# A change to a kernel

A Trainium2 kernel in Tile. Each change is traced through the code before it is run; then its result is given, and at the end why.

## The inputs

From the reference program:

~~~python
kernel_name = 'mk_perceiver_d1_seqx_r4_3a2d67'
~~~

The reference program's inputs, by name, type and shape:

~~~text
x: float32 [64, 64, 256]
ctx_1024: float32 [64, 256, 256]
L0_xattn_Wq: float32 [256, 256]
L0_xattn_bq: float32 [256]
L0_xattn_Wk: float32 [256, 256]
L0_xattn_bk: float32 [256]
L0_xattn_Wv: float32 [256, 256]
L0_xattn_bv: float32 [256]
L0_xattn_Wo: float32 [256, 256]
L0_xattn_bo: float32 [256]
L0_attn_w_qkv: float32 [256, 768]
L0_attn_b_qkv: float32 [768]
L0_attn_w_out: float32 [256, 256]
L0_attn_b_out: float32 [256]
L0_ffn_w_gate: float32 [1024, 256]
L0_ffn_w_up: float32 [1024, 256]
L0_ffn_w_down: float32 [256, 1024]
~~~

## The kernel

This version passes the check below. Lines that stand in the diff are not repeated here, as marked.

~~~python
# ... lines 1 to 3 stand in the diff
from concourse import mybir
from concourse._compat import with_exitstack
F32 = mybir.dt.float32
BF16 = mybir.dt.bfloat16
AF = mybir.ActivationFunctionType
ALU = mybir.AluOpType
AX = mybir.AxisListType
PSUM = bass.MemoryType.PSUM
P = 128
D = 256
H = 16
E = D // H
KC = D // P
NJ = P // (2 * E)
B = 64
# ... lines 19 to 28 stand in the diff
NEG = -3.0e38
EPS = 1e-5
@with_exitstack
def tile_perceiver(ctx: ExitStack, tc: tile.TileContext, a: dict, out: bass.AP):
    nc = tc.nc
    order = ctx.enter_context(ExitStack())
    const = ctx.enter_context(tc.tile_pool(name="const", bufs=1))
    io = ctx.enter_context(tc.tile_pool(name="io", bufs=3))
    act = ctx.enter_context(tc.tile_pool(name="act", bufs=2))
    att = ctx.enter_context(tc.tile_pool(name="att", bufs=2))
    small = ctx.enter_context(tc.tile_pool(name="small", bufs=4))
    ps_sc = ctx.enter_context(tc.tile_pool(name="ps_sc", bufs=1, space=PSUM))
    ps_mm = ctx.enter_context(tc.tile_pool(name="ps_mm", bufs=4, space=PSUM))
    def mm_tile(name, dtype=F32):
        return ps_mm.tile([P, 512 if dtype == F32 else 1024], dtype, tag="mm", name=name)
    def constant(name, dtype=F32, eng=None):
        src = a[name]
        t = const.tile(list(src.shape), dtype, name=name)
# ... lines 47 to 54 stand in the diff
        nc.sync.dma_start(t, a["ctx"][bp])
        return t
    cTs = {0: load_ctx(0)}
    wT = {n: constant("w" + n, eng=nc.sync) for n in "kv"}
    bkc = constant("bk_c")
    xs = {0: load_x(0)}
    ident = constant("ident")
    wT["q"] = constant("wq", eng=nc.sync)
    par = constant("par")
    qpar = constant("qpar")
    bqc, bqkc = constant("bq_c"), constant("bqk_c")
    bqc, bqkc = constant("bq_c"), constant("bqk_c")
    sel = constant("sel", BF16)
    cTs[1] = load_ctx(1)
    wT["o"] = constant("wo", eng=nc.sync)
    causal = constant("causal")
    bvc, bv2c = constant("bv_c"), constant("bv2_c")
    brow = att.tile([P, 2, D], F32, tag="PT", name="brow")
    for i, name in enumerate(("bo_r", "bo2_r")):
        nc.scalar.dma_start(brow[:, i, :], a[name])
    xs[1] = load_x(1)
    wqkv = constant("wqkv", eng=nc.sync)
    wout = constant("wout", eng=nc.sync)
    ident16 = const.tile([P, P], BF16, name="ident16")
# ... lines 79 to 85 stand in the diff
    def query_bias(col, name):
        t = const.tile([P, KC, 2], F32, name=name)
        for hg in range(KC):
            nc.vector.tensor_scalar(t[:, hg, :], qpar, col[:, hg:hg + 1], None, ALU.mult)
        return t
    bqm, bqm2 = query_bias(bqc, "bqm"), query_bias(bqkc, "bqm2")
    def out_bias(w, vcol, brow, name):
        rep = att.tile([P, KC, P], F32, tag="PS", name=f"rep_{name}")
        nc.vector.tensor_copy(rep, vcol.unsqueeze(2).to_broadcast([P, KC, P]))
        pm = mm_tile(f"ob_{name}")
        for kc in range(KC):
            nc.tensor.matmul(pm[:, 0:D], rep[:, kc, :], w[:, kc, :], start=(kc == 0),
                             stop=(kc == KC - 1))
        t = const.tile([P, D], F32, name=name)
        nc.vector.tensor_tensor(t, pm[:, 0:D], brow, ALU.add)
        return t
    msl = []
    for i in range(2):
# ... lines 104 to 157 stand in the diff
        return pm
    def queries(w, bias, xnT, name, qm, hg):
        pm = features(w, hg * P, xnT, f"q_{name}_{hg}")
        for h in range(2):
            nc.scalar.activation(qm[:, hg, :, h, :], pm.rearrange("p (b q) -> p b q", q=T),
                                 AF.Identity, bias=bias[:, hg, h:h + 1], scale=qpar[:, h:h + 1])
    def keys(w, c0, bias, src, name, kT, hg):
        pm = features(w, c0 + hg * P, src, f"k_{name}_{hg}")
# ... lines 166 to 177 stand in the diff
            nc.tensor.matmul(pm[:, 0:D], yT[:, kc, i * P:(i + 1) * P], w[:, kc, :], start=(kc == 0),
# ... lines 179 to 189 stand in the diff
                nc.tensor.matmul(sc[:, j, hg * S:(hg + 1) * S],
                                 qm[r, hg, b, :, :].rearrange("p h q -> p (h q)"),
                                 kT[r, hg, k0:k0 + S], start=True, stop=True)
        nm = small.tile([P, NJ, KC], F32, tag="nm", name=f"nm_{n}")
        nc.vector.tensor_reduce(nm, sc.rearrange("p j (c s) -> p j c s", s=S), AX.X, ALU.max,
                                negate=True)
        ms = msl[n % 2]
        nc.vector.tensor_copy(ms[:, :, 0:KC], nm)
        nc.vector.tensor_tensor(nm, nm, ms[:, :, 0:KC], ALU.subtract)
        nc.vector.tensor_copy(ms[:, :, KC:2 * KC], nm)
        nc.vector.tensor_tensor(ms[:, :, 2 * KC:3 * KC], nm, ms[:, :, KC:2 * KC], ALU.subtract)
        return ms
    def max_rows(n, ms):
        pt = mm_tile(f"mtp_{n}", BF16)
        nc.tensor.transpose(pt[:, 0:P], ms.rearrange("p j s -> p (j s)"), ident16)
        mT = small.tile([P, P], BF16, tag="mT", name=f"mT_{n}", bufs=2)
# ... lines 206 to 212 stand in the diff
                r = slice(2 * E * j, 2 * E * (j + 1))
                nc.tensor.matmul(sc[:, j, hg * S:(hg + 1) * S], sel[r, hg, :],
                                 mT[r, :].unsqueeze(1).to_broadcast([2 * E, SC, P]),
                                 start=True, stop=False, skip_group_check=True)
            for c in range(SC):
                for j in range(NJ):
                    r = slice(2 * E * j, 2 * E * (j + 1))
                    o = hg * S + c * P
                    nc.tensor.matmul(sc[:, j, o:o + P], kT[r, hg, k0 + c * P:k0 + (c + 1) * P],
                                     qm[r, hg, b, :, :].rearrange("p h q -> p (h q)"),
                                     start=False, stop=True, skip_group_check=True)
        pT = att.tile([P, NJ, KC, SC, P], F32, tag="PT", name=f"PT_{n}")
        pS = att.tile([P, NJ, KC, P], F32, tag="PS", name=f"PS_{n}")
        for j in range(0, NJ, 2):
            nc.scalar.activation(pT[:, j:j + 2].rearrange("p j c k n -> p j (c k n)"), sc[:, j:j + 2, :],
                                 AF.Exp)
            nc.gpsimd.tensor_tensor(pS[:, j:j + 2], pT[:, j:j + 2, :, 0, :], pT[:, j:j + 2, :, 1, :],
                                    ALU.add)
        return pT, pS
    def cross_av(n, pT, pS, v, yT):
        av = mm_tile(f"av_{n}")
        for hg in range(KC):
            for c in range(SC):
                for j in range(NJ):
                    d0 = hg * P + 2 * E * j
                    nc.tensor.matmul(av[2 * E * j:2 * E * (j + 1), hg * P:(hg + 1) * P],
                                     v[:, (n % 2) * SC + c, d0:d0 + 2 * E], pT[:, j, hg, c, :],
                                     start=(c == 0), stop=(c == SC - 1))
        for hg in range(KC):
            for j in range(NJ):
                nc.tensor.matmul(av[2 * E * j:2 * E * (j + 1), D + hg * P:D + (hg + 1) * P],
                                 ones[:, 0:2 * E], pS[:, j, hg, :], start=True, stop=True)
        a4 = av.rearrange("p (c h q) -> p c h q", h=2, q=T)
        t = small.tile([P, 2 * KC, T], F32, tag="keep", name=f"keep_{n}", bufs=2)
        nc.scalar.activation(t, a4[:, :, 0, :], AF.Copy, scale=par[:, 0:1])
        leave(1, lambda: cross_out(n, a4, t, yT))
# ... lines 249 to 264 stand in the diff
            d["y"] = ln_rstd(d["mv"], nm)
        def norm():
            d["xn"] = ln_apply(xg, d["mv"], d["y"], nm)
        def turn(kc):
            if not kc:
                d["xnT"] = act.tile([P, KC, NT], F32, tag="xnT", name=f"xnT_{nm}")
            transposed(d["xn"], nm, d["xnT"], kc)
        def query(hg):
            if not hg:
                d["qm"] = act.tile([P, KC, G, 2, T], F32, tag="sqm", name=f"sqm_{g}", bufs=1)
            queries(wqkv, bqm2, d["xnT"], nm, d["qm"], hg)
        def key(hg):
            if not hg:
                d["kT"] = act.tile([P, KC, NT], F32, tag="skT", name=f"skT_{g}", bufs=1)
            keys(wqkv, D, bqkc[:, KC + hg:KC + hg + 1], d["xnT"], nm, d["kT"], hg)
        def value(i0):
            if not i0:
                d["v"] = act.tile([P, NI, D], F32, tag="sv", name=f"sv_{g}", bufs=1)
            values(wqkv, 2 * D, d["xnT"], nm, d["v"], i0)
        def scores(hg, j0):
            scs = [mm_tile(f"ssc_{g}_{hg}_{j0 + i}") for i in range(2)]
            for b in range(G):
                for h in range(2):
                    for i in range(2):
                        r = slice(2 * E * (j0 + i), 2 * E * (j0 + i + 1))
                        nc.tensor.matmul(scs[i][h * T:(h + 1) * T, b * T:(b + 1) * T],
                                         d["qm"][r, hg, b, h, :], d["kT"][r, hg, b * T:(b + 1) * T],
                                         start=True, stop=True)
            for i in range(2):
                leave(0, lambda i=i: masked(hg, j0 + i, scs[i]))
# ... lines 295 to 301 stand in the diff
            nc.gpsimd.tensor_tensor(t, t, mx.unsqueeze(2).to_broadcast([P, G, T]), ALU.subtract)
        def exps(hg, j0):
            for j in (j0, j0 + 1):
                nc.scalar.activation(s[hg, j], s[hg, j], AF.Exp)
        def normalise(hg, j0):
            for j in (j0, j0 + 1):
                leave(1, lambda j=j: divided(hg, j))
        def divided(hg, j):
            t = s[hg, j]
            tot = small.tile([P, G], F32, tag="stot", name=f"stot_{nm}_{hg}_{j}")
            nc.vector.reduce_sum(tot, t, axis=AX.X)
            nc.vector.reciprocal(tot, tot)
            nc.gpsimd.tensor_tensor(t, t, tot.unsqueeze(2).to_broadcast([P, G, T]), ALU.mult)
        def transpose(hg, j0):
            for j in (j0, j0 + 1):
                t = s.pop((hg, j))
                pt = mm_tile(f"stp_{g}_{hg}_{j}")
                for bp in range(G // 2):
                    nc.tensor.transpose(pt[:, bp * P:(bp + 1) * P],
                                        t[:, 2 * bp:2 * bp + 2, :].rearrange("p b k -> p (b k)"),
# ... lines 322 to 328 stand in the diff
            av = [mm_tile(f"sav_{g}_{hg}_{bl}") for bl in range(2)]
            for bp in range(G // 2):
                for bl in range(2):
                    r = slice(bl * T, (bl + 1) * T)
                    for j in range(NJ):
                        d0 = hg * P + 2 * E * j
                        nc.tensor.matmul(av[bl][2 * E * j:2 * E * (j + 1), bp * P:(bp + 1) * P],
# ... lines 336 to 342 stand in the diff
        def keep(hg, bl, a4, t):
            y4 = d["yT"][:, hg, :].rearrange("p (bp bl q) -> p bp bl q", bl=2, q=T)
            nc.vector.scalar_tensor_tensor(y4[:, :, bl, :], a4[:, :, 1, :], par[:, 1:2], t, ALU.mult,
# ... lines 346 to 369 stand in the diff
        nc.vector.tensor_reduce(amax, src, AX.X, ALU.max, apply_absolute_value=True)
        nc.vector.tensor_scalar(amax, amax, EPS, None, ALU.max)
        scale = small.tile([P, k], F32, tag=f"qscale{k}", name=f"qscale_{name}")
        nc.vector.reciprocal(scale, amax)
        nc.vector.tensor_scalar(scale, scale, 127.0, None, ALU.mult)
        unit = small.tile([P, k], F32, tag=f"qunit{k}", name=f"qunit_{name}")
        nc.vector.tensor_scalar(unit, amax, 1.0 / 127.0, None, ALU.mult)
# ... lines 377 to 382 stand in the diff
            d["y"] = ln_rstd(d["mv"], nm)
        def norm():
            d["xn"] = ln_apply(xg, d["mv"], d["y"], nm)
        def row_scales():
            leave(0, scale_rows)
        def scale_rows():
            scale, unit = row_scale(d["xn"], f"x{g}")
            u = d["u"] = small.tile([P, 2, NI], F32, tag="units", name=f"units_{g}", bufs=2)
            nc.vector.tensor_scalar(u[:, 0, :], unit, g_unit, None, ALU.mult)
            nc.vector.tensor_scalar(u[:, 1, :], unit, u_unit, None, ALU.mult)
            for i in range(NI):
                nc.vector.tensor_scalar(d["xn"][:, i, :], d["xn"][:, i, :], scale[:, i:i + 1], MAGIC,
                                        ALU.mult, ALU.add)
        def round_rows():
            d["q"] = act.tile([P, NI, D], BF16, tag="q", name=f"q_{nm}", bufs=1)
            nc.vector.tensor_scalar(d["q"], d["xn"], MAGIC, 127.0, ALU.subtract, ALU.min)
        def turn_rows():
            pt = mm_tile(f"qtp_{nm}", BF16)
            for i in range(NI):
                for kc in range(KC):
# ... lines 403 to 409 stand in the diff
                for kc in range(KC):
                    nc.tensor.matmul(pm, d["qT"][:, i, kc, :], w[:, kc, n0:n0 + 512],
                                     start=(kc == 0), stop=(kc == KC - 1))
            if not n0:
                h[i] = act.tile([P, 1, FF], F32, tag="h", name=f"h_{nm}_{i}")
            sl = act.tile([P, 512], F32, tag="silu", name=f"silu_{nm}_{i}_{n0}")
            nc.scalar.activation(sl, gate, AF.Silu, scale=d["u"][:, 0, i:i + 1])
            leave(1, lambda: nc.vector.scalar_tensor_tensor(
                h[i][:, 0, n0:n0 + 512], up, d["u"][:, 1, i:i + 1], sl, ALU.mult, ALU.mult))
        def scale_hidden(i):
            scs[i], units[i] = row_scale(h[i], f"h{nm}_{i}")
            nc.vector.tensor_tensor(units[i], units[i], d_unit, ALU.mult)
        def scale_up(i):
            nc.scalar.activation(h[i], h[i], AF.Identity, scale=scs[i], bias=magic)
        def subtract(i):
            hq = hqs[i] = act.tile([P, FF], BF16, tag="hq", name=f"hq_{nm}_{i}", bufs=1)
            nc.vector.tensor_scalar(hq, h[i][:, 0, :], MAGIC, 127.0, ALU.subtract, ALU.min)
        def turn_hidden(i):
            pt = mm_tile(f"hqtp_{nm}_{i}", BF16)
            for k in range(FC):
                nc.tensor.transpose(pt[:, k * P:(k + 1) * P], hqs[i][:, k * P:(k + 1) * P], ident16)
            t = hqs[i] = act.tile([P, FC, P], BF16, tag="hqT", name=f"hqT_{nm}_{i}")
            nc.scalar.copy(t.rearrange("p k n -> p (k n)"), pt)
        def down(i):
            pm = mm_tile(f"down_{nm}_{i}")
            for k in range(FC):
                nc.tensor.matmul(pm[:, 0:D], hqs[i][:, k, :], wd[:, k, :], start=(k == 0),
                                 stop=(k == FC - 1))
            leave(0, lambda: nc.vector.scalar_tensor_tensor(
                xg[:, i, :], pm[:, 0:D], units[i], xg[:, i, :], ALU.mult, ALU.add))
        def first_half(i):
            if i >= 3:
                turn_hidden(i - 3)
            if i >= 2 and i - 2 < NI:
                scale_up(i - 2)
                leave(1, lambda: subtract(i - 2))
            if i < NI:
                gate_up(i, 0)
        def second_half(i):
            if i < NI:
                gate_up(i, 512)
            if i >= 3:
                down(i - 3)
# ... lines 453 to 459 stand in the diff
            steps += [(True, 1, lambda i=i: first_half(i)), (True, 1, lambda i=i: second_half(i))]
        return steps + [(False, 1, store)]
    LEFT = 4
    streams = [[], []]
    count = [1, 1]
    ready = [0, 0]
    place = [0]
    later = []
    owner = [None]
    clock = [0]
    def leave(delay, f):
        later.append((clock[0] + delay, owner[0], f))
    def tick():
        clock[0] += 1
        flush()
    def flush(whose=None):
        go = [e for e in later if whose == "all" or e[0] <= clock[0] or (whose is not None and
                                                                        e[1] == whose)]
        later[:] = [e for e in later if e not in go]
        for _, _, f in go:
            f()
    def run(k):
        flush(k)
        owner[0] = k
        _, _, f = streams[k].pop(0)
        f()
# ... lines 486 to 494 stand in the diff
                run(k)
# ... lines 496 to 508 stand in the diff
        streams[k] += steps
        count[k] = len(steps)
    mvs = {}
# ... lines 512 to 529 stand in the diff
            if g:
                add_bias(xs[g], bo_r, 2 * hg)
            yield
    def project(bp, half):
        if half == 0:
            kTs[bp] = att.tile([P, KC, 2 * S], F32, tag="kT", name=f"kT_{bp}")
        if half < 2:
            keys(wT["k"], 0, bkc[:, half:half + 1], cTs[bp], f"a{bp}", kTs[bp], half)
        if half == 2:
            vs[bp] = att.tile([P, 2 * SC, D], F32, tag="v", name=f"v_{bp}")
        if half >= 2:
            values(wT["v"], 0, cTs[bp], f"a{bp}", vs[bp], 2 * (half - 2))
        if half == 3 and bp + 2 < B // 2:
            cTs[bp + 2] = load_ctx(bp + 2)
    order.enter_context(tc.manual_schedule(engines={
        mybir.EngineType.PE, mybir.EngineType.Activation, mybir.EngineType.DVE,
        mybir.EngineType.Pool}))
    first = prepare(0)
    for _ in range(3):
        next(first)
        flush()
    for half in range(4):
        project(0, half)
    for _ in first:
# ... lines 554 to 610 stand in the diff
    while streams[0]:
        fill()
        flush()
    begin(1, ffn(NG - 1, xs[NG - 1]))
    finish(1)
    order.close()
def _layouts(inputs):
    import ml_dtypes
    import numpy as np
    def f(name):
        return np.asarray(inputs[name], dtype=np.float32)
    def tiles(w):
        return w.reshape(w.shape[0] // P, P, w.shape[1]).transpose(1, 0, 2)
    def column(v):
        return v.reshape(-1, P).T
    def row(v):
        return np.broadcast_to(v, (P, v.shape[0]))
    bqkv = f("L0_attn_b_qkv")
    first = (np.arange(P) // E) % 2 == 0
    par = np.stack([first, ~first], 1).astype(np.float32)
    slot = np.arange(P) % 32
# ... lines 632 to 638 stand in the diff
        "qpar": par * E ** -0.5,
        "sel": np.broadcast_to(sel[:, :, None], (P, KC, P)).astype(ml_dtypes.bfloat16),
        "causal": np.where(np.arange(T)[None, :] <= q[:, None], 0.0, NEG).astype(np.float32),
        "bq_c": column(f("L0_xattn_bq")), "bk_c": column(f("L0_xattn_bk")),
        "bv_c": column(f("L0_xattn_bv")), "bo_r": row(f("L0_xattn_bo")),
        "bqk_c": column(bqkv[:2 * D]), "bv2_c": column(bqkv[2 * D:]),
        "bo2_r": row(f("L0_attn_b_out")),
        "wqkv": tiles(f("L0_attn_w_qkv")), "wout": tiles(f("L0_attn_w_out")),
        "wgate": tiles(f("L0_ffn_w_gate").T), "wup": tiles(f("L0_ffn_w_up").T),
        "wdown": tiles(f("L0_ffn_w_down").T),
    }
    for n in "qkvo":
        r["w" + n] = tiles(f("L0_xattn_W" + n).T)
    return {k: np.ascontiguousarray(v) for k, v in r.items()}
def kernel(**inputs):
    import concourse.bacc as _bacc
    import concourse.tile as _tile
    from concourse import mybir as _mybir
    from concourse.bass_utils import run_bass_kernel_spmd as _run
    nc = _bacc.Bacc("TRN2", target_bir_lowering=False, num_devices=1)
    arrays, args = {}, {}
    for name, arr in _layouts(inputs).items():
# ... lines 661 to 669 stand in the diff
~~~

## The check

Each version is built for the chip and then run in the instruction-level simulator with its race detector on. The run must end, and the outputs must be finite and agree with the reference within bounds. A version can fail by a data race, a semaphore race, a deadlock, NaN or inf, wrong values, a read of memory that it has not written, or a refusal by the build. The simulator fills memory that was never written with NaN and refuses most reads of bytes that still belong to an earlier tile. Tile gives a tile its slot at its first write; tiles of one tag take their slots in the order in which the code first writes them, while other ready work may be reordered; a deadlock over slots is found when the kernel is built.

## Change 1, to the kernel above

~~~diff
--- before.py
+++ after.py
@@ -1,3 +1,4 @@
+import itertools
 from contextlib import ExitStack
 import concourse.bass as bass
 import concourse.tile as tile
@@ -19,10 +20,11 @@
 T = 64
 S = 256
 SC = S // P
-G = 8
-NG = B // G
-NT = G * T
-NI = NT // P
+GB = (4, 4, 8, 8, 8, 8, 8, 6, 6, 4)
+NG = len(GB)
+FIRST = [sum(GB[:g]) for g in range(NG)]
+GROUP = [g for g in range(NG) for _ in range(GB[g])]
+MT = max(GB) * T // P
 FF = 1024
 FC = FF // P
 MAGIC = 12582912.0
@@ -47,8 +49,9 @@
         (eng or nc.scalar).dma_start(t, src)
         return t
     def load_x(g):
-        t = io.tile([P, NI, D], F32, tag="x", name=f"x_{g}", bufs=4)
-        nc.sync.dma_start(t, a["x"][g])
+        i0, ni = FIRST[g] * T // P, GB[g] * T // P
+        t = io.tile([P, ni, D], F32, tag="x", name=f"x_{g}", bufs=5)
+        nc.sync.dma_start(t, a["x"][:, i0:i0 + ni, :])
         return t
     def load_ctx(bp):
         t = io.tile([P, KC, 2 * S], F32, tag="cT", name=f"cT_{bp}", bufs=2)
@@ -79,7 +82,7 @@
     nc.vector.tensor_copy(ident16, ident)
     magic = const.tile([P, 1], F32, name="magic")
     nc.gpsimd.memset(magic, MAGIC)
-    mhalf = const.tile([P, NI], F32, name="mhalf")
+    mhalf = const.tile([P, MT], F32, name="mhalf")
     nc.gpsimd.memset(mhalf, -0.5)
     ones = const.tile([P, P], F32, name="ones")
     nc.gpsimd.memset(ones, 1.0)
@@ -104,54 +107,66 @@
         t = const.tile([P, NJ, 32], BF16, name=f"msl_{i}")
         nc.gpsimd.memset(t, 0.0)
         msl.append(t)
-    def load_quantised(name, ni, no, eng):
-        raw = att.tile([P, ni, no], F32, tag="PT", name=f"wffn_{name}")
-        eng.dma_start(raw, a["w" + name])
-        flat = raw.rearrange("p c d -> p (c d)")
-        part = small.tile([P, 1], F32, tag="wpart", name=f"wpart_{name}")
-        nc.vector.tensor_reduce(part, flat, AX.X, ALU.add, apply_absolute_value=True)
+    weights = {}
+    def quantised(name, ni, no):
+        t = const.tile([P, ni, no], BF16, name=f"wq_{name}")
+        unit = const.tile([P, 1], F32, name=f"unit_{name}")
+        weights[name] = t, unit
+        k = ni // 2
+        raw = [act.tile([P, FF], F32, tag="h", name=f"wffn_{name}_{i}") for i in range(2)]
+        for i in range(2):
+            nc.sync.dma_start(raw[i].rearrange("p (c d) -> p c d", d=no),
+                              a["w" + name][:, i * k:(i + 1) * k, :])
+        yield
+        part = small.tile([P, 2], F32, tag="wpart", name=f"wpart_{name}")
+        for i in range(2):
+            nc.vector.tensor_reduce(part[:, i:i + 1], raw[i], AX.X, ALU.add,
+                                    apply_absolute_value=True)
+        yield
         total = mm_tile(f"wtotal_{name}")
-        nc.tensor.matmul(total[:, 0:1], ones, part, start=True, stop=True)
-        unit = const.tile([P, 1], F32, name=f"unit_{name}")
+        for i in range(2):
+            nc.tensor.matmul(total[:, 0:1], ones, part[:, i:i + 1], start=(i == 0), stop=(i == 1))
         nc.vector.tensor_scalar(unit, total[:, 0:1], 1.0 / (P * ni * no), EPS, ALU.mult, ALU.max)
         scale = small.tile([P, 1], F32, tag="wscale", name=f"wscale_{name}")
         nc.vector.reciprocal(scale, unit)
-        nc.vector.tensor_scalar(flat, flat, scale, MAGIC, ALU.mult, ALU.add)
-        nc.vector.tensor_scalar(flat, flat, MAGIC + 1.0, MAGIC - 1.0, ALU.min, ALU.max)
-        t = const.tile([P, ni, no], BF16, name=f"wq_{name}")
-        nc.gpsimd.tensor_scalar(t.rearrange("p c d -> p (c d)"), flat, MAGIC, None, ALU.subtract)
-        return t, unit
+        for i in range(2):
+            yield
+            nc.vector.tensor_scalar(raw[i], raw[i], scale, MAGIC, ALU.mult, ALU.add)
+            nc.vector.tensor_scalar(raw[i], raw[i], MAGIC + 1.0, MAGIC - 1.0, ALU.min, ALU.max)
+            nc.gpsimd.tensor_scalar(t[:, i * k:(i + 1) * k, :].rearrange("p c d -> p (c d)"), raw[i],
+                                    MAGIC, None, ALU.subtract)
+        yield
     def ln_stats(src, name, mv, tiles):
         for i in tiles:
             st = small.tile([P, 6], F32, tag="st", name=f"st_{name}_{i}")
             nc.vector.bn_stats(st, src[:, i, :])
             nc.vector.bn_aggr(mv[:, i, :], st)
     def ln_rstd(mv, name):
-        var = small.tile([P, NI], F32, tag="var", name=f"var_{name}")
+        var = small.tile([P, mv.shape[1]], F32, tag="var", name=f"var_{name}")
         nc.gpsimd.tensor_scalar(var, mv[:, :, 1], EPS, None, ALU.add)
-        y = small.tile([P, NI], F32, tag="rstd", name=f"rstd_{name}")
-        nc.gpsimd.tensor_tensor(y, var, mhalf, ALU.pow)
-        t = small.tile([P, NI], F32, tag="newton", name=f"newton_{name}")
+        y = small.tile([P, mv.shape[1]], F32, tag="rstd", name=f"rstd_{name}")
+        nc.gpsimd.tensor_tensor(y, var, mhalf[:, 0:mv.shape[1]], ALU.pow)
+        t = small.tile([P, mv.shape[1]], F32, tag="newton", name=f"newton_{name}")
         nc.gpsimd.tensor_tensor(t, y, y, ALU.mult)
         nc.gpsimd.tensor_tensor(t, t, var, ALU.mult)
         nc.gpsimd.tensor_scalar(t, t, -0.5, 1.5, ALU.mult, ALU.add)
         nc.gpsimd.tensor_tensor(y, y, t, ALU.mult)
         return y
     def ln_apply(src, mv, y, name):
-        xn = act.tile([P, NI, D], F32, tag="xn", name=f"xn_{name}", bufs=2)
-        for i in range(NI):
+        xn = act.tile(list(src.shape), F32, tag="xn", name=f"xn_{name}", bufs=2)
+        for i in range(src.shape[1]):
             nc.vector.tensor_scalar(xn[:, i, :], src[:, i, :], mv[:, i, 0:1], y[:, i:i + 1],
                                     ALU.subtract, ALU.mult)
         return xn
-    def moments(name):
-        return small.tile([P, NI, 2], F32, tag="mv", name=f"mv_{name}")
+    def moments(name, ni):
+        return small.tile([P, ni, 2], F32, tag="mv", name=f"mv_{name}")
     def transposed(src, name, t, kc):
         pt = mm_tile(f"tp_{name}_{kc}")
-        for i in range(NI):
+        for i in range(src.shape[1]):
             nc.tensor.transpose(pt[:, i * P:(i + 1) * P], src[:, i, kc * P:(kc + 1) * P], ident)
-        nc.scalar.copy(t[:, kc, :], pt)
+        nc.scalar.copy(t[:, kc, :], pt[:, 0:t.shape[2]])
     def features(w, c0, src, name):
-        pm = mm_tile(name)
+        pm = mm_tile(name)[:, 0:src.shape[2]]
         for kc in range(KC):
             nc.tensor.matmul(pm, w[:, kc, c0:c0 + P], src[:, kc, :], start=(kc == 0),
                              stop=(kc == KC - 1))
@@ -166,12 +181,13 @@
         nc.scalar.activation(kT[:, hg, :], pm, AF.Identity, bias=bias)
     def values(w, c0, src, name, v, i0):
         pm = mm_tile(f"v_{name}_{i0}")
-        for i in range(2):
+        k = min(2, v.shape[1] - i0)
+        for i in range(k):
             for kc in range(KC):
                 nc.tensor.matmul(pm[:, i * D:(i + 1) * D],
                                  src[:, kc, (i0 + i) * P:(i0 + i + 1) * P],
                                  w[:, kc, c0:c0 + D], start=(kc == 0), stop=(kc == KC - 1))
-        nc.scalar.copy(v[:, i0:i0 + 2, :], pm.rearrange("p (i d) -> p i d", d=D))
+        nc.scalar.copy(v[:, i0:i0 + k, :], pm[:, 0:k * D].rearrange("p (i d) -> p i d", d=D))
     def add_projected(w, yT, xg, name, i):
         pm = mm_tile(f"o_{name}_{i}")
         for kc in range(KC):
@@ -179,11 +195,13 @@
                              stop=(kc == KC - 1))
         leave(0, lambda: nc.vector.tensor_tensor(xg[:, i, :], pm[:, 0:D], xg[:, i, :], ALU.add))
     def add_bias(xg, bias, i0):
-        nc.gpsimd.tensor_tensor(xg[:, i0:i0 + 2, :], xg[:, i0:i0 + 2, :],
-                                bias.unsqueeze(1).to_broadcast([P, 2, D]), ALU.add)
+        k = min(2, xg.shape[1] - i0)
+        if k > 0:
+            nc.gpsimd.tensor_tensor(xg[:, i0:i0 + k, :], xg[:, i0:i0 + k, :],
+                                    bias.unsqueeze(1).to_broadcast([P, k, D]), ALU.add)
     def scores_max(n, qm, kT):
         sc = ps_sc.tile([P, NJ, 512], F32, tag="sc", name=f"sc_{n}")
-        b, k0 = n % G, (n % 2) * S
+        b, k0 = n - FIRST[GROUP[n]], (n % 2) * S
         for hg in range(KC):
             for j in range(NJ):
                 r = slice(2 * E * j, 2 * E * (j + 1))
@@ -206,7 +224,7 @@
         nc.scalar.copy(mT, pt[:, 0:P])
         return mT
     def probabilities(n, qm, kT, mT):
-        b, k0 = n % G, (n % 2) * S
+        b, k0 = n - FIRST[GROUP[n]], (n % 2) * S
         sc = ps_sc.tile([P, NJ, 512], F32, tag="sc", name=f"scT_{n}")
         for hg in range(KC):
             for j in range(NJ):
@@ -249,16 +267,18 @@
     def cross_out(n, a4, t, yT):
         nc.vector.scalar_tensor_tensor(t, a4[:, :, 1, :], par[:, 1:2], t, ALU.mult, ALU.add)
         nc.vector.reciprocal(t[:, KC:, :], t[:, KC:, :])
-        b = n % G
+        b = n - FIRST[GROUP[n]]
         nc.vector.tensor_tensor(yT[:, :, b * T:(b + 1) * T], t[:, 0:KC, :], t[:, KC:, :], ALU.mult)
     def later_stats(src, name, mv, tiles):
         leave(0, lambda: ln_stats(src, name, mv, tiles))
     def self_attention(g, xg, yTa):
         nm = f"s{g}"
+        G, NI = GB[g], xg.shape[1]
+        NT = NI * P
         d, s, pTs = {}, {}, {}
         def add_cross(i):
             if not i:
-                d["mv"] = moments(nm)
+                d["mv"] = moments(nm, NI)
             add_projected(wT["o"], yTa, xg, f"a{g}", i)
             later_stats(xg, nm, d["mv"], (i,))
         def root():
@@ -295,7 +315,7 @@
         def masked(hg, j, sc):
             k = f"{nm}_{hg}_{j}"
             t = s[hg, j] = att.tile([P, G, T], F32, tag="s", name=f"s_{k}", bufs=4)
-            nc.vector.tensor_tensor(t, sc.rearrange("p (b k) -> p b k", k=T),
+            nc.vector.tensor_tensor(t, sc[:, 0:NT].rearrange("p (b k) -> p b k", k=T),
                                     causal.unsqueeze(1).to_broadcast([P, G, T]), ALU.add)
             mx = small.tile([P, G], F32, tag="smax", name=f"smax_{k}")
             nc.vector.tensor_reduce(mx, t, AX.X, ALU.max)
@@ -322,7 +342,7 @@
                                         ident)
                 pT = pTs[hg, j] = att.tile([P, G // 2, P], F32, tag="spT", name=f"spT_{g}_{hg}_{j}",
                                            bufs=4)
-                nc.scalar.copy(pT.rearrange("p b n -> p (b n)"), pt)
+                nc.scalar.copy(pT.rearrange("p b n -> p (b n)"), pt[:, 0:NT])
         def product(hg):
             if not hg:
                 d["yT"] = act.tile([P, KC, NT], F32, tag="yT", name=f"yT_{nm}", bufs=3)
@@ -336,7 +356,7 @@
                                          d["v"][r, bp, d0:d0 + 2 * E], pTs[hg, j][r, bp, :], start=True,
                                          stop=True)
             for bl in range(2):
-                a4 = av[bl].rearrange("p (bp h q) -> p bp h q", h=2, q=T)
+                a4 = av[bl][:, 0:NT].rearrange("p (bp h q) -> p bp h q", h=2, q=T)
                 t = small.tile([P, G // 2, T], F32, tag="skeep", name=f"skeep_{g}_{hg}_{bl}", bufs=2)
                 nc.scalar.activation(t, a4[:, :, 0, :], AF.Copy, scale=par[:, 0:1])
                 leave(1, lambda bl=bl, a4=a4, t=t: keep(hg, bl, a4, t))
@@ -346,24 +366,26 @@
                                            ALU.add)
         def add_self(i):
             if not i:
-                mvs[g] = moments(f"f{g}")
+                mvs[g] = moments(f"f{g}", NI)
             add_projected(wout, d["yT"], xg, nm, i)
             later_stats(xg, f"f{g}", mvs[g], (i,))
         def step(pe, lag, *calls):
             return pe, lag, lambda: [f(*k) for f, *k in calls]
         return [
-            *(step(True, 1, (add_cross, i)) for i in range(NI)), step(False, 1, (root,)),
-            step(False, 2, (norm,)), step(True, 1, (turn, 0)), step(True, 1, (turn, 1)),
+            *(step(True, 0, (add_cross, i)) for i in range(NI)), step(False, 1, (root,)),
+            step(False, 2, (norm,)), step(True, 1, (turn, 0)), step(True, 0, (turn, 1)),
             step(True, 1, (query, 0)),
-            step(True, 1, (key, 0)), step(True, 1, (query, 1)), step(True, 1, (key, 1)),
-            step(True, 1, (scores, 0, 0)), step(True, 1, (value, 0)), step(True, 1, (scores, 0, 2)),
-            step(True, 1, (value, 2), (exps, 0, 0)), step(False, 1, (normalise, 0, 0), (exps, 0, 2)),
-            step(True, 3, (transpose, 0, 0), (normalise, 0, 2)), step(True, 1, (scores, 1, 0)),
-            step(True, 2, (transpose, 0, 2)), step(True, 1, (scores, 1, 2)),
+            step(True, 0, (key, 0)), step(True, 0, (query, 1)), step(True, 0, (key, 1)),
+            step(True, 1, (scores, 0, 0)), step(True, 0, (value, 0)), step(True, 0, (scores, 0, 2)),
+            *([step(True, 1, (value, 2), (exps, 0, 0))] if NI > 2 else
+              [step(False, 1, (exps, 0, 0))]),
+            step(False, 1, (normalise, 0, 0), (exps, 0, 2)),
+            step(True, 3, (transpose, 0, 0), (normalise, 0, 2)), step(True, 0, (scores, 1, 0)),
+            step(True, 2, (transpose, 0, 2)), step(True, 0, (scores, 1, 2)),
             step(True, 1, (product, 0), (exps, 1, 0)), step(False, 1, (normalise, 1, 0), (exps, 1, 2)),
             step(True, 3, (transpose, 1, 0), (normalise, 1, 2)), step(False, 1, (add_bias, xg, bo2_r, 0)),
             step(True, 2, (transpose, 1, 2)), step(True, 1, (product, 1), (add_bias, xg, bo2_r, 2)),
-            *(step(True, 1, (add_self, i)) for i in range(NI))]
+            *(step(True, not i, (add_self, i)) for i in range(NI))]
     def row_scale(src, name):
         k = src.shape[1]
         amax = small.tile([P, k], F32, tag=f"amax{k}", name=f"amax_{name}")
@@ -377,6 +399,8 @@
         return scale, unit
     def ffn(g, xg):
         nm = f"f{g}"
+        NI = xg.shape[1]
+        (wg, g_unit), (wu, u_unit), (wd, d_unit) = (weights[k] for k in ("gate", "up", "down"))
         d, h, hqs, units, scs = {}, {}, {}, {}, {}
         def root():
             d["mv"] = mvs.pop(g)
@@ -403,7 +427,7 @@
                     o = (i * KC + kc) * P
                     nc.tensor.transpose(pt[:, o:o + P], d["q"][:, i, kc * P:(kc + 1) * P], ident16)
             qT = d["qT"] = act.tile([P, NI, KC, P], BF16, tag="qT", name=f"qT_{nm}", bufs=1)
-            nc.scalar.copy(qT.rearrange("p i k n -> p (i k n)"), pt)
+            nc.scalar.copy(qT.rearrange("p i k n -> p (i k n)"), pt[:, 0:NI * KC * P])
         def gate_up(i, n0):
             gate, up = mm_tile(f"gate_{nm}_{i}_{n0}"), mm_tile(f"up_{nm}_{i}_{n0}")
             for w, pm in ((wg, gate), (wu, up)):
@@ -453,7 +477,7 @@
             if 0 < i <= NI:
                 leave(0, lambda: scale_hidden(i - 1))
         def store():
-            nc.gpsimd.dma_start(out[g], xg)
+            nc.gpsimd.dma_start(out[:, FIRST[g] * T // P:FIRST[g] * T // P + NI, :], xg)
         steps = [(False, 1, root), (False, 2, norm), (False, 1, row_scales), (False, 2, round_rows),
                  (True, 1, turn_rows)]
         for i in range(NI + 3):
@@ -486,9 +510,13 @@
         owner[0] = None
         if streams[k]:
             ready[k] = place[0] + streams[k][0][1]
-    def fill():
+    def fill(to_come=0):
         place[0] += 1
         tick()
+        steps = sum(e[0] for k in range(2) for e in streams[k][:len(streams[k]) - LEFT * k])
+        for _ in range(-(-steps // to_come) if to_come else 1):
+            one_step()
+    def one_step():
         able = [k for k in range(2) if len(streams[k]) > LEFT * k and ready[k] <= place[0]]
         for k in list(able):
             if not streams[k][0][0]:
@@ -496,13 +524,14 @@
                 if not streams[k] or ready[k] > place[0] or not streams[k][0][0]:
                     able.remove(k)
         if able:
-            run(max(able, key=lambda k: (not k and len(streams[0]) > count[0] - NI,
+            run(max(able, key=lambda k: (not k and len(streams[0]) > count[0] - heads[0],
                                          len(streams[k]) / count[k] - 0.25 * k)))
     def finish(k):
         flush("all")
         while streams[k]:
             run(k)
             flush("all")
+    heads = [0]
     def begin(k, steps):
         if not streams[k]:
             ready[k] = place[0]
@@ -512,18 +541,19 @@
     qms, kTs, vs, yTs = {}, {}, {}, {}
     def prepare(g):
         nm = f"a{g}"
-        mv = moments(nm)
+        G, NI = GB[g], xs[g].shape[1]
+        mv = moments(nm, NI)
         ln_stats(xs[g], nm, mv, range(NI))
         yield
         y = ln_rstd(mv, nm)
         yield
         xn = ln_apply(xs[g], mv, y, nm)
         yield
-        xnT = act.tile([P, KC, NT], F32, tag="xnT", name=f"xnT_{nm}")
+        xnT = act.tile([P, KC, G * T], F32, tag="xnT", name=f"xnT_{nm}")
         for kc in range(KC):
             transposed(xn, nm, xnT, kc)
         qms[g] = act.tile([P, KC, G, 2, T], F32, tag="qm", name=f"qm_{g}")
-        yTs[g] = act.tile([P, KC, NT], F32, tag="yT", name=f"yT_a{g}", bufs=3)
+        yTs[g] = act.tile([P, KC, G * T], F32, tag="yT", name=f"yT_a{g}", bufs=3)
         yield
         for hg in range(KC):
             queries(wT["q"], bqm, xnT, nm, qms[g], hg)
@@ -554,57 +584,58 @@
         pass
     ms = scores_max(0, qms[0], kTs[0])
     bo_r = out_bias(wT["o"], bvc, brow[:, 0, :], "bo_r1")
-    ahead = iter(())
+    bo2_r = out_bias(wout, bv2c, brow[:, 1, :], "bo_r2")
+    add_bias(xs[0], bo_r, 0)
+    xs[2], xs[3] = load_x(2), load_x(3)
+    ternary = itertools.chain(quantised("gate", KC, FF), quantised("up", KC, FF),
+                              quantised("down", FC, D))
+    ahead = prepare(1)
     for n in range(B):
-        g, b, bp = n // G, n % G, n // 2
+        g, bp = GROUP[n], n // 2
+        G, b = GB[g], n - FIRST[g]
+        left = 5 * (G - b)
         mT = max_rows(n, ms)
         flush()
         if b == 0 and g:
             finish(0)
             begin(0, self_attention(g - 1, xs[g - 1], yTs[g - 1]))
+            heads[0] = xs[g - 1].shape[1]
             if g > 1:
                 begin(1, ffn(g - 2, xs[g - 2]))
-        fill()
-        if b == 2:
+        fill(left)
+        if (b > 0 if G == 4 else b == G // 2 - 2):
             next(ahead, None)
         flush()
         pT, pS = probabilities(n, qms[g], kTs[bp], mT)
-        fill()
+        next(ternary, None)
+        fill(left - 1)
         flush()
         tick()
         if bp + 1 < B // 2:
             project(bp + 1, 2 * (n % 2))
-        fill()
+        fill(left - 2)
         flush()
         if n + 1 < B:
-            ms = scores_max(n + 1, qms[(n + 1) // G], kTs[(n + 1) // 2])
+            ms = scores_max(n + 1, qms[GROUP[n + 1]], kTs[(n + 1) // 2])
         tick()
         cross_av(n, pT, pS, vs[bp], yTs[g])
         tick()
-        next(ahead, None)
-        fill()
+        if b >= G - 6:
+            next(ahead, None)
+        fill(left - 3)
         tick()
         if bp + 1 < B // 2:
             project(bp + 1, 2 * (n % 2) + 1)
-        fill()
-        if b == 1 and g + 1 < NG:
-            if g > 2:
-                while len(streams[1]) > count[1]:
-                    run(1)
-            if g:
-                xs[g + 1] = load_x(g + 1)
-            ahead = prepare(g + 1)
-        if n == 0:
-            bo2_r = out_bias(wout, bv2c, brow[:, 1, :], "bo_r2")
-        elif n == 1:
-            for i0 in range(0, NI, 2):
-                add_bias(xs[0], bo_r, i0)
-        elif n == 2:
-            wg, g_unit = load_quantised("gate", KC, FF, nc.sync)
-        elif n == 4:
-            wu, u_unit = load_quantised("up", KC, FF, nc.sync)
-        elif n == 6:
-            wd, d_unit = load_quantised("down", FC, D, nc.sync)
+        fill(left - 4)
+        next(ternary, None)
+        if b == 1 and 2 <= g < NG - 2:
+            while len(streams[1]) > count[1]:
+                run(1)
+            xs[g + 2] = load_x(g + 2)
+        if b == G - 1 and g + 2 < NG:
+            for _ in ahead:
+                pass
+            ahead = prepare(g + 2)
     finish(0)
     begin(0, self_attention(NG - 1, xs[NG - 1], yTs[NG - 1]))
     begin(1, ffn(NG - 2, xs[NG - 2]))
@@ -632,7 +663,7 @@
     sel = np.stack([(slot < 3 * KC) & (slot % KC == hg) for hg in range(KC)], 1)
     q = np.arange(P) % T
     r = {
-        "x": f("x").reshape(NG, NI, P, D).transpose(0, 2, 1, 3),
+        "x": f("x").reshape(-1, P, D).transpose(1, 0, 2),
         "ctx": f("ctx_1024").reshape(B // 2, 2 * S, KC, P).transpose(0, 3, 2, 1),
         "ident": np.eye(P, dtype=np.float32),
         "par": par,
@@ -661,9 +692,9 @@
         arrays[f"in_{name}_dram"] = arr
         args[name] = nc.dram_tensor(f"in_{name}_dram", arr.shape, _mybir.dt.from_np(arr.dtype),
                                     kind="ExternalInput").ap()
-    out = nc.dram_tensor("out_0_dram", (NG, P, NI, D), F32, kind="ExternalOutput").ap()
+    out = nc.dram_tensor("out_0_dram", (P, B * T // P, D), F32, kind="ExternalOutput").ap()
     with _tile.TileContext(nc) as tc:
         tile_perceiver(tc, args, out)
     r = _run(nc, [arrays], core_ids=[0])
-    got = r.results[0]["out_0_dram"].reshape(NG, P, NI, D)
-    return got.transpose(0, 2, 1, 3).reshape(B, T, D)
+    got = r.results[0]["out_0_dram"].reshape(P, B * T // P, D)
+    return got.transpose(1, 0, 2).reshape(B, T, D)
~~~

### Trace

1. The hunks in order.
- Lines 1–28: `GB = (4, 4, 8, 8, 8, 8, 8, 6, 6, 4)` replaces a fixed G; adds FIRST, GROUP, MT.
- `load_x`: variable `ni`, tag "x" from 4 to 5 slots, DRAM slice `i0:i0 + ni`.
- `mhalf`: [P, MT].
- `quantised`: a generator; raw weights move from "PT" to two "h" tiles.
- LN helpers, `features`, `values`, `add_bias`: sizes taken from shapes.
- `n - FIRST[GROUP[n]]` replaces `n % G`.
- `self_attention`: local G, NI, NT; PSUM reads cut to `0:NT`; lags of 0.
- `ffn`: weights from a dict; `store` by slice.
- `fill(to_come)`: several steps per call; `heads`.
- Main loop: two-ahead loads, new `next(ahead)` times, `next(ternary)`.
- Host layouts of x and out.

2. Group table. 4+4+40+6+6+4 = 64 = B, NG = 10, FIRST = 0, 4, 8, 16, 24, 32, 40, 48, 54, 60. All are even, so `FIRST[g] * T // P` is whole: 0, 2, 4, 8, ..., 30. NI is 2, 2, 4, 4, 4, 4, 4, 3, 3, 2. `n % 2` stays in step with context pairs, since both come from `n` itself. Indices agree.

3. Are partial PSUM tiles read past what was written? With NI = 2, `scores` writes b*T up to 256 and `masked` reads `sc[:, 0:NT]`, NT = 256. `transposed` writes NI*P and copies `0:t.shape[2]`. `product` writes bp up to G//2 = NI and reads `[:, 0:NT]`. `turn_rows` writes NI*KC*P columns and copies the same count. `values` with NI = 3 and i0 = 2 has k = 1 and copies `0:D`; with NI = 2 the step `(value, 2)` is dropped, and `exps` stays. `add_bias` at i0 = 2, NI = 2 has k = 0 and returns. Every read is covered.

4. Is `qms[g+1]` complete when `scores_max(n + 1, ...)` runs at b = G-1, before the drain at the loop's foot? `prepare` does its work in six `next` calls: stats, rstd, apply, transposes, two `queries`. G = 4: top calls at b = 1, 2, 3 plus calls after `cross_av` at b = 0, 1, 2 give 6. G = 8: one at b = 2 on top, then b = 2..6, giving 6. G = 6: one at b = 1, then b = 0..4, giving 6. Exactly enough in each. Group 8 has no drain (8 + 2 is not below 10), but its count is also 6 and the seventh call ends the generator.

5. Are the ternary weights ready? Each `quantised` uses five calls: loads, reductions, matmul and scale, half 0, half 1. Fifteen calls in all, two per n, so the last working call is the first of n = 7. `ffn` is first built at n = 8, where `weights[k]` is read. k*no is 1*1024 or 4*256, both FF. The two "h" slots are all a matrix uses; the next matrix's DMAs wait on readers already in the DVE and Pool order. The `total` group opens with `start=(i == 0)` and closes on i == 1. Operands are legal: GpSimd touches only SBUF.

6. Slots of "x". x_0..x_3 load first; x_4 at g = 2 takes the fifth slot; x_5 at g = 3 needs x_0. There `while len(streams[1]) > count[1]: run(1)` runs ffn(0) to its `store`, and `flush(k)` in `run` emits deferred adds first. At g = 7, x_9 needs x_4, and ffn(4) is likewise finished. The wait has its release emitted earlier.

7. Can several steps per `fill` block the four "mm" slots under the manual engine order? Readers left with delay 0 are flushed at any `run`, since `e[0] <= clock[0]`. Only delay 1 stays across the other stream's step: `product` holds two tiles, `gate_up` one (`up`; `gate` is read at once by ACT). That is three, leaving one slot for a tile with an immediate reader, such as `down` or a `prepare` transpose. `cross_av` comes after a `tick()`, and another tick empties it. A ternary `total` has an immediate DVE reader, but at n < 8 stream 1 is empty, so at most two slots are held. This closes.

8. The tag "xn" has two slots and three users: `prepare`, self norm, ffn norm. If all three overlapped, a DVE write could wait on a later reader. In a group of 6, add_cross ends at fill 2, root is fill 3, norm fill 5 and the second `turn` about fill 7, since each fill gives two steps and stream 1 has lag 1. `prepare`'s apply falls between fills 8 and 9. The self tile is read before then. In groups of 8 apply comes near fill 19, later still. In groups of 4 either ffn or `prepare` is absent. Two at most are live.

9. "qm" (2), "yT" (3) and "xnT" (2): yT_a(g) is live together with yT_a(g-1), later with yT_s(g-1); yT_a(g+1) is first written by `cross_out` after `finish(0)` has emitted the last readers. xnT alternates between `prepare` and self, each read out soon. `mv` holds four at worst. These close.

10. Space, bytes per partition, small tiles rounded to 32: const about 33,800; io 5*4096 + 2*4096 = 28,672; act 83,968 (h, xn, xnT 24,576; qm 16,384; yT 12,288; sqm, skT, sv 16,384; q, qT, silu, hq, hqT 14,336); att 57,344 (PT 16,384; PS, kT, v, s, spT 8192 each); small about 6,720. The tags `amax{k}`, `qscale{k}`, `qunit{k}` now also exist for k = 2 and 3: six tags of four, 768. Sum about 211,270. The Trainium skill's SBUF page gives about 208 KiB usable, 212,992. It fits with under 2 KiB to spare, so this is a thin margin.

11. The tail. `heads[0]` stays 3 for self_attention(9), which has two add_cross steps; it only feeds a priority. `fill()` with to_come = 0 runs one step. `finish(1)` drains ffn(8) and ffn(9), whose `mvs` exist by then. Dividing by `to_come` is safe, as `left - 4` is at least 1.

12. Weighing. No stale index, unwritten read or cycle was found. The riskiest new access is `qms[GROUP[n + 1]]` at a group's end, closed by `if (b > 0 if G == 4 else b == G // 2 - 2)` with `if b >= G - 6`, six calls exactly. What remains is the narrow SBUF sum and an unforeseen slot cycle. The forecast is a pass.

Verdict before the run: it passes the check (chance of passing: 77 in 100).

### Result

The version passed the check. It also gave the right result on a Trainium2 chip.

## Why change 1 passed

A near version read memory that it had not written, or went out of bounds:

~~~text
RuntimeError: Attempt to read data for sbuf tensor qm_8_9450 (id: 1064) accessed memory that's potentially conflicting with
  - qm_6_6465 (line 555, id: 743)
~~~

From that version to this one:

~~~diff
--- before.py
+++ after.py
@@ -373,5 +373,5 @@
             return pe, lag, lambda: [f(*k) for f, *k in calls]
         return [
-            *(step(True, min(i, 0), (add_cross, i)) for i in range(NI)), step(False, 1, (root,)),
+            *(step(True, 0, (add_cross, i)) for i in range(NI)), step(False, 1, (root,)),
             step(False, 2, (norm,)), step(True, 1, (turn, 0)), step(True, 0, (turn, 1)),
             step(True, 1, (query, 0)),
@@ -604,5 +604,5 @@
                 begin(1, ffn(g - 2, xs[g - 2]))
         fill(left)
-        if G == 4 and b or b == max(0, G // 2 - 2):
+        if (b > 0 if G == 4 else b == G // 2 - 2):
             next(ahead, None)
         flush()
@@ -621,5 +621,5 @@
         cross_av(n, pT, pS, vs[bp], yTs[g])
         tick()
-        if b >= G // 2 - 2:
+        if b >= G - 6:
             next(ahead, None)
         fill(left - 3)
~~~

The easiest break is the query tile at a group's end. At b = G-1, `scores_max(n + 1, qms[GROUP[n + 1]], ...)` is written before that trip's later `next(ahead, None)`, and before the drain `for _ in ahead`. `prepare` needs six calls: stats, rstd, apply, transposes, then one `queries` per hg. All six must come earlier.

`if b >= G - 6:` keeps it right. With G = 6 it gives calls at b = 0..4, five, and the call after `fill(left)` at b = 1 makes six. With G = 8 the calls at b = 2..6 plus one make six; with G = 4, three and three.

The near version had `if b >= G // 2 - 2:`, the same calls for G = 8 and G = 4, but from b = 1 for G = 6: b = 1..4 plus one, five in time. Group 7 is the first with G = 6, and it prepares group 8. `queries` for hg = 1 is then written after the read. Tag "qm" has two slots, so `qm_8` takes the place of `qm_6`, which are the two tiles in the message. That the hg = 1 half is the one read stale is likely; the message does not say. The rule comes from the code's count and the message.

The trace in hindsight. The forecast was right. Step 4 decided it: it counted calls before `scores_max` for G = 4, 8 and 6 and found "Exactly enough in each", and the near version falls one short at G = 6. Recounted: fifteen ternary calls end at n = 7, and the SBUF parts add to about 211,270 of about 212,800 bytes. The result settles the doubts left in step 12, the narrow SBUF sum and a slot cycle, since the build accepted the kernel. Step 7's argument on the "mm" slots is bounded by hand, and the build supports it.

To carry over. When a generator's work is spread over loop trips of varying length, count for each length the `next` calls written before the first read of its tile, not the calls in the whole group.
